# A change to a kernel

A Trainium2 kernel in raw Bass. Each change is traced through the code before it is run; then its result is given, and at the end why.

## The inputs

From the reference program:

~~~python
kernel_name = 'mk_seq_postln_d1_jaxref_r8_17b564'
~~~

The reference program's inputs, by name, type and shape:

~~~text
L0_attn_x: float32 [16, 512, 128]
L0_attn_Wz: float32 [128, 256]
L0_attn_Win: float32 [128, 648]
L0_attn_Wzg: float32 [256, 512]
L0_attn_Wout: float32 [512, 128]
L0_attn_dt_bias: float32 [8]
L0_attn_A_log: float32 [8]
L0_attn_D_param: float32 [8]
L0_ffn_P_w: float32 [64, 128]
L0_ffn_U1: float32 [12, 64]
L0_ffn_U2: float32 [12, 64]
L0_ffn_U3: float32 [12, 64]
L0_ffn_W1: float32 [12, 512, 128]
L0_ffn_W2: float32 [12, 128, 512]
L0_ffn_b2: float32 [12, 128]
~~~

## The kernel

This version passes the check below. Parts that the changes do not touch are left out, as marked.

~~~python
from contextlib import ExitStack
import numpy as np
import concourse.bass as bass
from concourse import mybir
F32 = mybir.dt.float32
F32R = mybir.dt.float32r
I32 = mybir.dt.int32
U32 = mybir.dt.uint32
ALU = mybir.AluOpType
ACT = mybir.ActivationFunctionType
AX = mybir.AxisListType
P = 128
D = 128
NB, T = 16, 512
NC = T // P
H, HD, NS = 8, 64, 64
NQ = H // 2
DI = H * HD
DZ = 2 * D
NK = DZ // P
E, TOPK = 12, 3
HID = 512
NH = HID // P
NG = E * D // T
EG = E // NG
NR = 3
B2ROW = 32
DTROW = 64
LOROW = 32
LN_EPS = 1e-5
MIX_USES = (
    [("xT", "xT", 1), ("dtB", "dt_raw", 1), ("BC", "BC", 1)]
    + [(f"z{k}", "silu", k + 1) for k in range(NK)]
    + [(f"X{c}", "Xd", c + 1) for c in range(NC)]
    + [(f"zg{q}", "zg", q + 1) for q in range(NQ)]
    + [("G", "Gm", 1), ("cum", "cumexp", 1), ("ends", "ends", 1)]
    + [(f"st{c}", "state", c + 1) for c in range(NC - 1)]
    + [("seg0", "segexp", 1)]
    + [u for q in range(NQ) for u in (
        (f"decb{q}", "decb", q + 1), (f"inter{q}", "inter", q + 1), (f"XT{q}", "skip", q + 1),
        (f"seg{2 * q + 1}", "segexp", 2 * q + 2), (f"seg{2 * q + 2}", "segexp", 2 * q + 3), (f"intra{q}", "y", q + 1))
       if u[0] != f"seg{2 * NQ}"]
    + [("out", "v", 1)]
)
MIX_USE = {u[0]: n for n, u in enumerate(MIX_USES)}
NX = 3
class Batch:
    def __init__(self, reg, off):
        self.reg, self.off = reg, off
    def prev(self):
        return Batch(self.reg, self.off - 1)
    def index(self):
        if self.reg is None:
            return self.off
        return self.reg + self.off if self.off else self.reg
class Product:
    def __init__(self, sem, name, n, step=1):
        self.sem, self.name, self.n, self.step = sem, name, n, step
        self.done = 0
def layer_program(nc, x, Wz, Win, Wzg, Wout, dt_bias, A_log, D_param, P_w, U1T, U2T, U3T, W1T, W2T, b2, out):
    ctx = ExitStack()
    with ctx:
        def sb(name, shape, dt=F32):
            return ctx.enter_context(nc.sbuf_tensor(name, shape, dt))
        w1_hi, w1_lo = sb("w1_hi", [P, E, HID], F32R), sb("w1_lo", [P, E, HID], F32R)
        w2_hi, w2_lo = sb("w2_hi", [P, NH, E * D], F32R), sb("w2_lo", [P, NH, E * D], F32R)
        wbc_hi, wbc_lo = sb("wbc_hi", [P, 2 * NS], F32R), sb("wbc_lo", [P, 2 * NS], F32R)
        wz_hi, wz_lo = sb("wz_hi", [P, DZ], F32R), sb("wz_lo", [P, DZ], F32R)
        wx_hi, wx_lo = sb("wx_hi", [P, DI], F32R), sb("wx_lo", [P, DI], F32R)
        wzg_hi, wzg_lo = sb("wzg_hi", [P, NK, DI], F32R), sb("wzg_lo", [P, NK, DI], F32R)
        wbdt = sb("wbdt", [P, P])
        wout = sb("wout", [P, NQ, D])
        router = sb("router", [P, P])
        b2_sb = sb("b2_sb", [NS, D])
        ident, upper = sb("ident", [P, P]), sb("upper", [P, P])
        strict_r = sb("strict_r", [P, P], F32R)
        pick_f, pick = sb("pick_f", [P, E]), sb("pick", [P, E], F32R)
        pairs = sb("pairs", [P, DI], F32R)
        iota_i, iota_e = sb("iota_i", [P, E], I32), sb("iota_e", [P, E])
        bias_b, neg_a, d_col = sb("bias_b", [P, H]), sb("neg_a", [P, H]), sb("d_col", [P, NQ])
        x_in = sb("x_in", [P, NC, D])
        xT = sb("xT", [P, T])
        xT_hi, xT_lo = sb("xT_hi", [P, T], F32R), sb("xT_lo", [P, T], F32R)
        BT, CT = sb("BT", [NS, T]), sb("CT", [NS, T])
        B_tok = sb("B_tok", [P, NC, NS])
        Xd = sb("Xd", [P, NC, DI])
        Ua_hi, Ua_lo = sb("Ua_hi", [P, T], F32R), sb("Ua_lo", [P, T], F32R)
        Gm = sb("Gm", [P, NC, P])
        Wt = sb("Wt", [P, 2, 2 * T])
        S = sb("S", [NS, NC - 1, DI])
        pw, ut = S[:, 0, 0:D], S[:, 0, D:2 * D]
        decb = sb("decb", [P, T])
        yt = sb("yt", [P, T])
        zg = sb("zg", [P, NQ, T])
        dt_s = sb("dt_s", [P, 6, NC * H])
        delta, a = sb("delta", [P, NC, H]), sb("a", [P, NC, H])
        a_hi, a_lo = sb("a_hi", [P, NC, H], F32R), sb("a_lo", [P, NC, H], F32R)
        ends = sb("ends", [P, (NC - 1) * H])
        total = sb("total", [NS, NC * H])
        silu = Wt[:, 0, :].rearrange("p (k t) -> p k t", k=NK)
        pairs_f = Wt[:, 1, 0:DI]
        strict = Wt[:, 0, 0:P]
        Xde = Wt[:, :, :].rearrange("p a b -> p (a b)")[:, 0:(NC - 1) * DI].rearrange("p (c n) -> p c n", c=NC - 1)
        rows = sb("rows", [P, T])
        rows_s = sb("rows_s", [P, T], F32R)
        fbuf = sb("fbuf", [P, 4, T])
        x1 = fbuf[:, 0, :].rearrange("p (c d) -> p c d", c=NC)
        x1T = fbuf[:, 1, :]
        acc = sb("acc", [P, NC, D])
        acc_odd = sb("acc_odd", [P, D])
        wide = [fbuf[:, 2, :], fbuf[:, 3, :]]
        sp_hi, sp_lo = sb("sp_hi", [P, NH, T], F32R), sb("sp_lo", [P, NH, T], F32R)
        lg = fbuf[:, 3, 0:NC * NR * E].rearrange("p (g e) -> p g e", e=E)
        mx = fbuf[:, 3, NC * NR * E:NC * NR * (E + 8)].rearrange("p (g e) -> p g e", e=8)
        ix = sb("ix", [P, NC * NR, 8], U32)
        hot = fbuf[:, 2, 0:TOPK * NC * NR * E].rearrange("p (k g e) -> p k g e", k=TOPK, g=NC * NR)
        ssum, srec = sb("ssum", [P, NC * NR]), sb("srec", [P, NC * NR])
        dw2_new, dw2 = sb("dw2_new", [P, NC, E]), sb("dw2", [P, NC, E])
        dwpad = sb("dwpad", [P, NC, DTROW])
        st6, mv, nrm = sb("st6", [P, NC, 6]), sb("mv", [P, NC, 2]), sb("nrm", [P, 6, NC])
        xb = [ctx.enter_context(nc.psum_tensor(f"mix_bank{n}", [P, T], F32)) for n in range(NX)]
        hb = [ctx.enter_context(nc.psum_tensor(f"exp_bank{n}", [P, T], F32)) for n in range(NH)]
        rb = ctx.enter_context(nc.psum_tensor("row_bank", [P, T], F32))
        prods = {}
        def product(name, n, step=1):
            prods[name] = Product(ctx.enter_context(nc.semaphore(name)), name, n, step)
        for name, n in dict(
            ps_xT=1, xT=1, xT_lo=1, ps_dtB=1, dt_raw=1, dt_v=15, dt_s=2, dt_q=1, a_split=1, ps_BC=1, BC=1,
            ps_z=NK, tanh=NK, silu=NK, silu_hi=NK, silu_lo=NK, ps_X=NC, Xd=NC, ps_zg=NQ, zg=NQ,
            ps_G=1, Gm=1, ps_cum=1, cumexp=1, cum_hi=1, cum_lo=1, ps_ends=1, ends=1, Xde=NC - 1,
            ps_st=NC - 1, state=NC - 1, st_tmp=NC - 2, ps_decb=NQ, decb=NQ, Ua=2 * NQ, Ua_lo=2 * NQ, ps_seg=2 * NQ, segexp=2 * NQ,
            W=2 * NQ, ps_inter=NQ, inter=NQ, ps_XT=NQ, skip=NQ, ps_intra=NQ, y=NQ, gated=NQ, ps_out=1, v=1,
            ln1_v=7, ln1_s=2, x1=1, ps_x1T=1, x1T=1, ps_lg=1, lg=1, rt_v=8, rt_s=1, dw=1, ps_dwT=1, dwT=1, dw_hi=1,
            dw_lo=1, ps_row=E, xw=E, xw_hi=E, xw_lo=E, ps_h=E - 1, ps_h_full=NH, gelu=NH, gelu_hi=NH, gelu_lo=NH // 2, gelu_lo_v=NH // 2, ps_b2=1, acc=1,
            ps_y=NC * NG, comb=NC * (E + 1), ln2_v=7, ln2_s=2, o=1,
        ).items():
            product(name, n)
        product("x_in", 1, 16)
        product("stored", 1, 16)
        sems = {n: ctx.enter_context(nc.semaphore("set_" + n)) for n in
                ("mix_w", "win", "wbdt", "small", "decay_par", "ring0", "ring1", "ring2", "ring3", "w_hi", "w_lo0", "w_lo1", "masks", "cast", "chain", "alog", "ps_r", "router", "pad")}
        waited = {}
        def wait(eng, name, b, k=None):
            p = prods[name]
            v = b.off * p.n * p.step + (p.n if k is None else k) * p.step
            seen = waited.setdefault(id(eng), {})
            if (b.reg is None and v <= 0) or seen.get(name, -10**9) >= v:
                return
            seen[name] = v
            eng.wait_ge(p.sem, v if b.reg is None else b.reg * (p.n * p.step) + v)
        def alone(eng):
            eng.nop(nofuse=True)
        def sig(name, ins):
            p = prods[name]
            p.done += 1
            ins.then_inc(p.sem, p.step)
        def link(eng, name, b, ins, count):
            count[0] += 1
            sig(name, ins)
            wait(eng, name, b, count[0])
        def mm3(ps, pairs, start=True, stop=True, before=lambda j: None):
            last = None
            n = len(pairs)
            for j, (s_hi, s_lo, m_hi, m_lo) in enumerate(pairs):
                before(j)
                nc.tensor.matmul(ps, s_hi, m_hi, start=start and j == 0, stop=False)
                nc.tensor.matmul(ps, s_hi, m_lo, start=False, stop=False)
                last = nc.tensor.matmul(ps, s_lo, m_hi, start=False, stop=stop and j == n - 1)
            return last
        def mix_bank(b, use):
            n = MIX_USE[use]
            if n >= NX:
                before, owner = n - NX, b
            else:
                before, owner = max(m for m in range(len(MIX_USES)) if m % NX == n), b.prev()
            _, reader, k = MIX_USES[before]
            wait(nc.tensor, reader, owner, k)
            return xb[n % NX]
        def bank_of(use):
            return xb[MIX_USE[use] % NX]
        tok = lambda c: slice(c * P, (c + 1) * P)
        PE, DVE, AC, PO, SP = nc.tensor, nc.vector, nc.scalar, nc.gpsimd, nc.sync
        NW = 2 * E
        RING = 4
# ... lines 185 to 187 left out
        def w_tile(k):
            if k < E:
                return W1T[:, k, :], w1_hi[:, k, :], w1_lo[:, k, :]
            kc, g = divmod(k - E, NG)
            cols = slice(g * T, (g + 1) * T)
            return W2T[kc * P:(kc + 1) * P, cols], w2_hi[:, kc, cols], w2_lo[:, kc, cols]
        def setup(eng):
            if eng is SP:
# ... lines 196 to 201 left out
                for k in range(NW):
                    if k == RING:
                        for j in range(2):
                            SP.dma_start(d_col[j * HD:(j + 1) * HD, :],
                                         D_param.rearrange("(q j) -> j q", j=2)[j, :].partition_broadcast(HD),
                                         allow_slow_non_contiguous=True).then_inc(sems["small"], 16)
                        SP.dma_start(wout[:, :, :], Wout.rearrange("(q p) n -> p q n", p=P)).then_inc(sems["small"], 16)
                        SP.dma_start(pw, P_w[:, :]).then_inc(sems["small"], 16)
                        SP.wait_ge(sems["pad"], 2)
                        for r, u in enumerate((U1T, U2T, U3T)):
                            SP.dma_start(ut[:, r * E:(r + 1) * E], u[:, :]).then_inc(sems["small"], 16)
                        SP.dma_start(b2_sb[B2ROW:B2ROW + E, :], b2[:, :]).then_inc(sems["small"], 16)
                    if k >= RING:
# ... lines 215 to 218 left out
            if eng is PO:
                PO.memset(wbdt[:, :], 0.0).then_inc(sems["pad"], 1)
                PO.memset(ut, 0.0).then_inc(sems["pad"], 1)
                for m, v in ((ident[:, :], 0.0), (upper[:, :], 1.0), (strict, 1.0)):
                    PO.memset(m, v).then_inc(sems["masks"], 1)
                PO.memset(pick_f[:, :], 0.0).then_inc(sems["masks"], 1)
                PO.memset(pairs_f, 0.0).then_inc(sems["masks"], 1)
                PO.memset(dwpad[:, :, :], 0.0).then_inc(sems["masks"], 1)
                PO.memset(decb[:, 0:P], 0.0).then_inc(sems["masks"], 1)
                PO.iota(iota_i[:, :], pattern=[[1, E]], base=0, channel_multiplier=0).then_inc(sems["masks"], 1)
                PO.wait_ge(sems["masks"], 8)
# ... lines 230 to 237 left out
                PO.affine_select(out=pairs_f, in_=pairs_f, compare_op=ALU.not_equal, fill=1.0, base=-DTROW,
                                 pattern=[[-1, H], [0, HD]], channel_multiplier=1).then_inc(sems["masks"], 1)
                PO.wait_ge(sems["masks"], 13)
                PO.affine_select(out=pick_f[:, :], in_=pick_f[:, :], compare_op=ALU.not_equal, fill=1.0, base=-LOROW,
                                 pattern=[[-1, E]], channel_multiplier=1).then_inc(sems["masks"], 1)
                PO.affine_select(out=pairs_f, in_=pairs_f, compare_op=ALU.not_equal, fill=1.0, base=-DTROW - LOROW,
                                 pattern=[[-1, H], [0, HD]], channel_multiplier=1).then_inc(sems["masks"], 1)
                PO.wait_ge(sems["decay_par"], 32)
                PO.wait_ge(sems["chain"], 4)
            if eng is DVE:
                DVE.wait_ge(sems["win"], 16)
                DVE.wait_ge(sems["pad"], 1)
                DVE.tensor_copy(wbdt[:, 0:NS], st_win[:, 0:NS]).then_inc(sems["wbdt"], 1)
                DVE.tensor_copy(wbdt[:, NS:NS + H], st_win[:, 2 * NS:2 * NS + H]).then_inc(sems["wbdt"], 1)
                win_parts = ((st_win[:, 0:2 * NS], wbc_hi[:, :], wbc_lo[:, :]), (st_win[:, 2 * NS + H:], wx_hi[:, :], wx_lo[:, :]))
                z_parts = ((st_wz, wz_hi[:, :], wz_lo[:, :]), (st_wzg, wzg_hi[:, :, :], wzg_lo[:, :, :]))
                for n, parts in enumerate((win_parts, z_parts)):
                    if n == 1:
                        DVE.wait_ge(sems["mix_w"], 32)
                        DVE.tensor_scalar(st_wzg, st_wzg, 0.5, None, ALU.mult).then_inc(sems["chain"], 1)
                        DVE.wait_ge(sems["chain"], 2)
                    for src, hi, _ in parts:
# ... lines 260 to 266 left out
                DVE.tensor_copy(pick[:, :], pick_f[:, :]).then_inc(sems["cast"], 1)
                DVE.tensor_copy(pairs[:, :], pairs_f).then_inc(sems["cast"], 1)
                DVE.tensor_copy(iota_e[:, :], iota_i[:, :]).then_inc(sems["cast"], 1)
                for c in range(NC):
                    DVE.tensor_copy(rows_s[:, tok(c)], decb[:, 0:P]).then_inc(sems["cast"], 1)
                DVE.wait_ge(sems["cast"], 8 + NC)
            if eng is PE:
                PE.wait_ge(sems["masks"], 15)
        def neg_a_ready(eng):
            if eng is AC:
                AC.wait_ge(sems["decay_par"], 32)
                AC.activation(neg_a[:, :], neg_a[:, :], ACT.Exp).then_inc(sems["alog"], 1)
            if eng is DVE:
                DVE.wait_ge(sems["alog"], 1)
                DVE.tensor_scalar(neg_a[:, :], neg_a[:, :], -1.0, None, ALU.mult).then_inc(sems["chain"], 1)
        def router_product(eng):
            if eng is PE:
                PE.wait_ge(sems["small"], 16 * 8)
                PE.wait_ge(sems["pad"], 2)
                PE.matmul(rb[:, 0:P], pw, ut, start=True, stop=True).then_inc(sems["ps_r"], 1)
            if eng is DVE:
                DVE.wait_ge(sems["ps_r"], 1)
                DVE.tensor_copy(router[:, :], rb[:, 0:P]).then_inc(sems["router"], 1)
        def split_expert_weights(eng, ks):
            for k in ks:
                _, hi, lo = w_tile(k)
                if eng is AC:
                    AC.wait_ge(sems[f"ring{k % RING}"], 16 * (k // RING + 1))
                    AC.copy(hi, fbuf[:, k % RING, :]).then_inc(sems["w_hi"], 1)
                if eng is (PO, DVE)[k % 2]:
                    eng.wait_ge(sems["w_hi"], k + 1)
                    eng.tensor_tensor(lo, fbuf[:, k % RING, :], hi.bitcast(F32), ALU.subtract).then_inc(sems[f"w_lo{k % 2}"], 1)
        def expert_weights_ready(eng):
            if eng in (PE, DVE, AC):
                eng.wait_ge(sems["w_lo0"], NW // 2)
                eng.wait_ge(sems["w_lo1"], NW // 2)
                eng.wait_ge(sems["w_hi"], NW)
            if eng is PE:
                eng.wait_ge(sems["router"], 1)
# ... lines 306 to 321 left out
        def mix_dt(eng, b):
# ... lines 323 to 331 left out
            if eng is AC:
                wait(AC, "ps_dtB", b)
                wait(AC, "ps_st", b.prev())
                AC.copy(B_tok[:, :, :], ps[:, :, 0:NS])
                wait(AC, "Xd", b.prev())
                sig("dt_raw", AC.copy(delta[:, :, :], ps[:, :, NS:NS + H]))
                wait(AC, "dt_v", b, 4)
                sig("dt_s", AC.activation(e, e, ACT.Exp))
                wait(AC, "dt_v", b, 5)
                sig("dt_s", AC.activation(m, u, ACT.Ln))
# ... lines 342 to 344 left out
            if eng is PO:
                n = [0]
                def step(ins):
                    link(PO, "dt_v", b, ins, n)
                    alone(PO)
                wait(PO, "dt_raw", b)
                step(PO.tensor_tensor(delta[:, :, :], delta[:, :, :], bias_b[:, :].unsqueeze(1).to_broadcast([P, NC, H]),
                                      ALU.add))
                step(PO.tensor_scalar(e, flat, 0.0, None, ALU.min))
                step(PO.tensor_scalar(flat, flat, 0.0, None, ALU.max))
                step(PO.tensor_tensor(e, e, flat, ALU.subtract))
                wait(PO, "dt_s", b, 1)
                alone(PO)
                step(PO.tensor_scalar(u, e, 1.0, None, ALU.add))
                step(PO.tensor_scalar(den, u, -1.0, None, ALU.add))
                step(PO.tensor_scalar(one, den, 0.0, None, ALU.is_equal))
                step(PO.tensor_tensor(den, den, one, ALU.add))
                wait(PO, "dt_q", b)
                step(PO.tensor_tensor(q, q, e, ALU.mult))
                wait(PO, "dt_s", b, 2)
                step(PO.tensor_tensor(q, q, m, ALU.mult))
                step(PO.tensor_tensor(one, one, e, ALU.mult))
                step(PO.tensor_tensor(q, q, one, ALU.add))
                step(PO.tensor_tensor(flat, flat, q, ALU.add))
                wait(PO, "ps_ends", b.prev())
                wait(PO, "Ua", b.prev())
                wait(PO, "Ua_lo", b.prev())
                step(PO.tensor_tensor(a[:, :, :], delta[:, :, :], neg_a[:, :].unsqueeze(1).to_broadcast([P, NC, H]), ALU.mult))
                step(PO.tensor_copy(a_hi[:, :, :], a[:, :, :]))
                sig("a_split", PO.tensor_tensor(a_lo[:, :, :], a[:, :, :], a_hi[:, :, :].bitcast(F32), ALU.subtract))
        def mix_bc(eng, b):
            if eng is PE:
                wait(PE, "xT_lo", b)
                ps = mix_bank(b, "BC")
                sig("ps_BC", mm3(ps[:, :], [(wbc_hi[:, :], wbc_lo[:, :], xT_hi[:, :], xT_lo[:, :])]))
            if eng is AC:
                wait(AC, "ps_BC", b)
                wait(AC, "ps_G", b.prev())
                wait(AC, "ps_inter", b.prev())
                AC.copy(BT[:, :], bank_of("BC")[0:NS, :])
                sig("BC", AC.copy(CT[:, :], bank_of("BC")[NS:2 * NS, :]))
        def mix_load_next(eng, b):
            if eng is SP:
                wait(SP, "ps_xT", b)
                wait(SP, "x1", b)
                sig("x_in", SP.dma_start(x_in[:, :, :], x_rows(Batch(b.reg, b.off + 1))))
        def x_rows(b):
            return x[b.index()].rearrange("(c p) d -> p c d", p=P) if b.reg is None else \
                x[bass.ds(b.index(), 1), :, :].rearrange("o (c p) d -> p (o c) d", p=P)
        def out_rows(b):
            return out[b.index()].rearrange("(c p) d -> p c d", p=P) if b.reg is None else \
                out[bass.ds(b.index(), 1), :, :].rearrange("o (c p) d -> p (o c) d", p=P)
        def mix_z(eng, b):
            for k in range(NK):
                if eng is PE:
                    wait(PE, "xT_lo", b)
                    ps = mix_bank(b, f"z{k}")
                    w = slice(k * P, (k + 1) * P)
                    sig("ps_z", mm3(ps[:, :], [(wz_hi[:, w], wz_lo[:, w], xT_hi[:, :], xT_lo[:, :])]))
                if eng is AC:
                    wait(AC, "ps_z", b, k + 1)
                    wait(AC, "ps_intra", b.prev())
                    sig("tanh", AC.activation(silu[:, k, :], bank_of(f"z{k}")[:, :], ACT.Tanh, scale=0.5))
                if eng is DVE:
                    wait(DVE, "tanh", b, k + 1)
                    sig("silu", DVE.scalar_tensor_tensor(silu[:, k, :], silu[:, k, :], 1.0, bank_of(f"z{k}")[:, :],
                                                         ALU.add, ALU.mult))
        def mix_silu_split(eng, b):
            for k in range(NK):
                if eng is AC:
                    wait(AC, "silu", b, k + 1)
                    wait(AC, "ps_y", b.prev().prev())
                    sig("silu_hi", AC.copy(sp_hi[:, k, :], silu[:, k, :]))
                if eng is PO:
                    wait(PO, "silu_hi", b, k + 1)
                    sig("silu_lo", PO.tensor_tensor(sp_lo[:, k, :], silu[:, k, :], sp_hi[:, k, :].bitcast(F32),
                                                    ALU.subtract))
        def mix_X(eng, b, cs):
            for c in cs:
                if eng is PE:
                    ps = mix_bank(b, f"X{c}")
                    sig("ps_X", mm3(ps[:, :], [(xT_hi[:, tok(c)], xT_lo[:, tok(c)], wx_hi[:, :], wx_lo[:, :])]))
                if eng is DVE:
                    wait(DVE, "ps_X", b, c + 1)
                    wait(DVE, "ps_intra", b.prev())
                    wait(DVE, "a_split", b)
                    sig("Xd", DVE.tensor_tensor(
                        Xd[:, c, :].rearrange("p (h n) -> p h n", h=H),
                        bank_of(f"X{c}")[:, :].rearrange("p (h n) -> p h n", h=H),
                        delta[:, c, :].unsqueeze(2).to_broadcast([P, H, HD]), ALU.mult))
        def mix_zg(eng, b):
            for q in range(NQ):
                if eng is PE:
                    wait(PE, "silu_lo", b)
                    ps = mix_bank(b, f"zg{q}")
                    w = slice(q * P, (q + 1) * P)
                    sig("ps_zg", mm3(ps[:, :], [(wzg_hi[:, k, w], wzg_lo[:, k, w], sp_hi[:, k, :], sp_lo[:, k, :])
                                                for k in range(NK)]))
                if eng is AC:
                    wait(AC, "ps_zg", b, q + 1)
                    wait(AC, "ps_out", b.prev())
                    sig("zg", AC.copy(zg[:, q, :], bank_of(f"zg{q}")[:, :]))
        def mix_scores(eng, b):
            if eng is PE:
                wait(PE, "BC", b)
                ps = mix_bank(b, "G")
                for c in range(NC):
                    last = PE.matmul(ps[:, tok(c)], BT[:, tok(c)], CT[:, tok(c)], start=True, stop=True)
                sig("ps_G", last)
                wait(PE, "a_split", b)
                ps = mix_bank(b, "cum")
                for c in range(1, NC):
                    last = PE.matmul(ps[DTROW:DTROW + H, tok(c - 1)], a[:, c, :], upper[:, :], start=True, stop=True)
                sig("ps_cum", last)
                ps = mix_bank(b, "ends")
                for part, first in ((a_hi, True), (a_lo, False)):
                    PE.matmul(ps[:, 0:(NC - 1) * H], strict_r[:, :], part[:, 0:NC - 1, :].rearrange("p c h -> p (c h)"),
                              start=first, stop=not first)
                sig("ps_ends", PE.matmul(ps[0:NS, 64:64 + NC * H], upper[:, P - 1:P].to_broadcast([P, NS]), a[:, :, :].rearrange("p c h -> p (c h)"),
                                         start=True, stop=True))
            R = slice(DTROW, DTROW + H)
            cols = (NC - 1) * P
            if eng is DVE:
                wait(DVE, "ps_G", b)
                wait(DVE, "W", b.prev())
                sig("Gm", DVE.tensor_tensor(Gm[:, :, :], bank_of("G")[:, :].rearrange("p (c t) -> p c t", c=NC),
                                            upper[:, :].unsqueeze(1).to_broadcast([P, NC, P]), ALU.mult))
                wait(DVE, "cumexp", b)
                wait(DVE, "ps_decb", b.prev())
                sig("cum_hi", DVE.tensor_copy(rows_s[R, 0:cols], rows[R, 0:cols]))
                wait(DVE, "cum_hi", b)
                sig("cum_lo", DVE.tensor_tensor(rows_s[DTROW + LOROW:DTROW + LOROW + H, 0:cols], rows[R, 0:cols],
                                                rows_s[R, 0:cols].bitcast(F32), ALU.subtract))
            if eng is AC:
                wait(AC, "ps_cum", b)
                wait(AC, "cum_lo", b.prev())
                sig("cumexp", AC.activation(rows[R, 0:cols], bank_of("cum")[R, 0:cols], ACT.Exp))
                wait(AC, "ps_ends", b)
                wait(AC, "Xde", b.prev())
                wait(AC, "state", b.prev())
                AC.activation(ends[:, :], bank_of("ends")[:, 0:(NC - 1) * H], ACT.Exp)
                sig("ends", AC.activation(total[:, :], bank_of("ends")[0:NS, 64:64 + NC * H], ACT.Exp))
            if eng is PO:
                for c in range(NC - 1):
                    wait(PO, "ends", b)
                    wait(PO, "Xd", b, c + 1)
                    wait(PO, "silu_lo", b)
                    sig("Xde", PO.tensor_tensor(
                        Xde[:, c, :].rearrange("p (h n) -> p h n", h=H), Xd[:, c, :].rearrange("p (h n) -> p h n", h=H),
                        ends[:, c * H:(c + 1) * H].unsqueeze(2).to_broadcast([P, H, HD]), ALU.mult))
        def mix_states(eng, b):
            for c in range(NC - 1):
                if eng is PE:
                    wait(PE, "Xde", b, c + 1)
                    ps = mix_bank(b, f"st{c}")
                    sig("ps_st", PE.matmul(ps[0:NS, :], B_tok[:, c, :], Xde[:, c, :], start=True, stop=True))
                if eng is DVE:
                    wait(DVE, "ps_st", b, c + 1)
                    wait(DVE, "ps_inter", b.prev())
                    if c == 0:
                        sig("state", DVE.tensor_copy(S[:, 0, :], bank_of("st0")[0:NS, :]))
                    else:
                        wait(DVE, "state", b, c)
                        sig("st_tmp", DVE.tensor_tensor(
                            S[:, c, :].rearrange("p (h n) -> p h n", h=H),
                            S[:, c - 1, :].rearrange("p (h n) -> p h n", h=H),
                            total[:, c * H:(c + 1) * H].unsqueeze(2).to_broadcast([NS, H, HD]), ALU.mult))
                        wait(DVE, "st_tmp", b, c)
                        sig("state", DVE.tensor_tensor(S[:, c, :], S[:, c, :], bank_of(f"st{c}")[0:NS, :], ALU.add))
        def mix_mask(eng, b, u, both=PO):
            HF = NC // 2
            q, f = divmod(u, 2)
            shape = [P, HF, 2, P]
            for on, name, dst, src in ((PO, "Ua", Ua_hi, a_hi), (both, "Ua_lo", Ua_lo, a_lo)):
                if eng is on:
                    wait(on, "a_split", b)
                    wait(on, "ps_seg", b if u else b.prev(), u if u else None)
                    sig(name, on.tensor_tensor(dst[:, :].rearrange("p (c j t) -> p c j t", c=HF, j=2),
                                               upper[:, :].unsqueeze(1).unsqueeze(1).to_broadcast(shape),
                                               src[:, f * HF:(f + 1) * HF, 2 * q:2 * q + 2].bitcast(F32).unsqueeze(3)
                                               .to_broadcast(shape), ALU.mult))
        def mix_decay(eng, b, u, lo_on=PO):
            q, f = divmod(u, 2)
            HF = NC // 2
            cs = slice(f * HF, (f + 1) * HF)
            half = slice(f * T, (f + 1) * T)
            if eng is PE:
                wait(PE, "Ua", b, u + 1)
                wait(PE, "Ua_lo", b, u + 1)
                ps = mix_bank(b, f"seg{u}")
                PE.matmul(ps[:, :], strict_r[:, :], Ua_hi[:, :], start=True, stop=False)
                sig("ps_seg", PE.matmul(ps[:, :], strict_r[:, :], Ua_lo[:, :], start=False, stop=True))
            if u + 1 < 2 * NQ:
                mix_mask(eng, b, u + 1, lo_on)
            if eng is AC:
                wait(AC, "ps_seg", b, u + 1)
                wait(AC, "ps_st", b)
                if q >= 2:
                    wait(AC, "ps_intra", b, q - 1)
                sig("segexp", AC.activation(Wt[:, q % 2, half], bank_of(f"seg{u}")[:, :], ACT.Exp))
            if eng is DVE:
                wait(DVE, "segexp", b, u + 1)
                wv = Wt[:, q % 2, half].rearrange("p (c j t) -> p c j t", c=HF, j=2)
                sig("W", DVE.tensor_tensor(wv, wv, Gm[:, cs, :].unsqueeze(2).to_broadcast([P, HF, 2, P]), ALU.mult))
        def mix_skip(eng, b, q):
            R = slice(DTROW, DTROW + LOROW + H)
            cols = (NC - 1) * P
            if eng is PE:
                wait(PE, "cum_lo", b)
                ps = mix_bank(b, f"decb{q}")
                sig("ps_decb", PE.matmul(ps[:, 0:cols], pairs[R, q * P:(q + 1) * P], rows_s[R, 0:cols], start=True, stop=True))
                wait(PE, "state", b)
                ps = mix_bank(b, f"inter{q}")
                for c in range(1, NC):
                    last = PE.matmul(ps[:, tok(c)], S[:, c - 1, q * P:(q + 1) * P], CT[:, tok(c)], start=True, stop=True)
                sig("ps_inter", last)
                ps = mix_bank(b, f"XT{q}")
                w = slice(q * P, (q + 1) * P)
                sig("ps_XT", mm3(ps[:, :], [(wx_hi[:, w], wx_lo[:, w], xT_hi[:, :], xT_lo[:, :])]))
            if eng is AC:
                wait(AC, "ps_decb", b, q + 1)
                wait(AC, "skip", b if q else b.prev(), q if q else None)
                sig("decb", AC.copy(decb[:, P:T], bank_of(f"decb{q}")[:, 0:cols]))
            if eng is DVE:
                wait(DVE, "ps_inter", b, q + 1)
                wait(DVE, "decb", b, q + 1)
                sig("inter", DVE.tensor_tensor(decb[:, P:T], bank_of(f"inter{q}")[:, P:T], decb[:, P:T], ALU.mult))
                wait(DVE, "ps_XT", b, q + 1)
                wait(DVE, "inter", b, q + 1)
                wait(DVE, "gated", b if q else b.prev(), q if q else None)
                sig("skip", DVE.scalar_tensor_tensor(yt[:, :], bank_of(f"XT{q}")[:, :], d_col[:, q:q + 1], decb[:, :],
                                                     ALU.mult, ALU.add))
        def mix_intra(eng, b, q):
            if eng is PE:
                wait(PE, "W", b, 2 * q + 2)
                ps = mix_bank(b, f"intra{q}")
                for c in range(NC):
                    for j in range(2):
                        h = 2 * q + j
                        at = (c * 2 + j) * P
                        last = PE.matmul(ps[j * HD:(j + 1) * HD, tok(c)], Xd[:, c, h * HD:(h + 1) * HD],
                                         Wt[:, q % 2, at:at + P], start=True, stop=True)
                sig("ps_intra", last)
            if eng is DVE:
                wait(DVE, "ps_intra", b, q + 1)
                wait(DVE, "skip", b, q + 1)
                sig("y", DVE.tensor_tensor(yt[:, :], bank_of(f"intra{q}")[:, :], yt[:, :], ALU.add))
                wait(DVE, "y", b, q + 1)
                wait(DVE, "zg", b, q + 1)
                sig("gated", DVE.tensor_tensor(zg[:, q, :], yt[:, :], zg[:, q, :], ALU.mult))
        def mix_out(eng, b):
            if eng is PE:
                wait(PE, "gated", b)
                ps = mix_bank(b, "out")
                for c in range(NC):
                    for q in range(NQ):
                        last = PE.matmul(ps[:, tok(c)], zg[:, q, tok(c)], wout[:, q, :], start=(q == 0), stop=(q == NQ - 1))
                sig("ps_out", last)
            if eng is DVE:
                wait(DVE, "ps_out", b)
                sig("v", DVE.tensor_tensor(x_in[:, :, :], bank_of("out")[:, :].rearrange("p (c d) -> p c d", c=NC),
                                           x_in[:, :, :], ALU.add))
        def norm_stats(eng, b, pre, src):
            veps, lnv, r0 = (nrm[:, k, :] for k in range(3))
# ... lines 609 to 618 left out
            if eng is AC:
# ... lines 620 to 622 left out
                sig(pre + "_s", AC.activation(r0, lnv, ACT.Exp, scale=-0.5))
        def norm_apply(eng, b, pre, src, dst, done, before_write):
            veps, lnv, r0, t0, t1, rstd = (nrm[:, k, :] for k in range(6))
            if eng is DVE:
# ... lines 627 to 639 left out
        def route_norm(eng, b):
            if eng is DVE:
                wait(DVE, "v", b)
            norm_stats(eng, b, "ln1", x_in)
            norm_apply(eng, b, "ln1", x_in, x1, "x1", lambda: wait(DVE, "acc", b.prev()))
        def route_transpose(eng, b):
            if eng is PE:
                wait(PE, "x1", b)
                wait(PE, "acc", b.prev())
                for c in range(NC):
                    last = PE.transpose(rb[:, tok(c)], x1[:, c, :], ident[:, :])
                sig("ps_x1T", last)
            if eng is AC:
                wait(AC, "ps_x1T", b)
                wait(AC, "xw", b.prev())
                sig("x1T", AC.copy(x1T, rb[:, :]))
# ... lines 656 to 668 left out
        def route_weights(eng, b):
            NGR = NC * NR
# ... lines 671 to 724 left out
        def expert_prep(eng, b, e):
            expert_row(eng, b, e)
            expert_split(eng, b, e)
# ... lines 728 to 792 left out
        def expert_b2(eng, b):
            R = slice(B2ROW, B2ROW + E)
# ... lines 795 to 805 left out
        def expert_out(eng, b, c, gs=range(NG)):
# ... lines 807 to 816 left out
                    def gelu_ready(k):
                        if m == 0:
                            wait(PE, ("gelu_lo", "gelu_lo_v")[k % 2], b, k // 2 + 1)
# ... lines 820 to 837 left out
        def expert_norm_stats(eng, b):
            if eng is DVE:
                wait(DVE, "comb", b)
            norm_stats(eng, b, "ln2", acc)
        def expert_norm(eng, b):
            norm_apply(eng, b, "ln2", acc, acc, "o", lambda: None)
            store(eng, b)
        def store(eng, b):
            if eng is SP:
                wait(SP, "o", b)
                sig("stored", SP.dma_start(out_rows(b), acc[:, :, :]))
        def experts(eng, b, es, ahead):
            for e in es:
                while ahead[0] <= min(e + 2, E - 1):
                    expert_prep(eng, b, ahead[0])
                    ahead[0] += 1
                expert_in(eng, b, e)
        def body(eng, b, front_next, norm_before=True):
            p, nxt = b.prev(), Batch(b.reg, b.off + 1)
            ahead = [4]
# ... lines 858 to 992 left out
        def _(eng):
            program(SP)
        @block.tensor
        def _(eng):
            program(PE)
        @block.vector
        def _(eng):
            program(DVE)
        @block.scalar
        def _(eng):
            program(AC)
        @block.gpsimd
        def _(eng):
            program(PO)
# ... lines 1007 to 1009 left out
def kernel(L0_attn_x, L0_attn_Wz, L0_attn_Win, L0_attn_Wzg, L0_attn_Wout, L0_attn_dt_bias, L0_attn_A_log,
# ... lines 1011 to 1024 left out
    aps = [nc.dram_tensor("in_" + k, v.shape, mybir.dt.from_np(v.dtype), kind="ExternalInput").ap() for k, v in arrays.items()]
    res = nc.dram_tensor("result", (NB, T, D), F32, kind="ExternalOutput").ap()
# ... lines 1027 to 1030 left out
~~~

## The check

Each version is built for the chip and then run in the instruction-level simulator with its race detector on. The run must end, and the outputs must be finite and agree with the reference within bounds. A version can fail by a data race, a semaphore race, a deadlock, NaN or inf, wrong values, a read of memory that it has not written, or a refusal by the build. The simulator fills memory that was never written with NaN and refuses most reads of bytes that still belong to an earlier tile.

## Change 1, to the kernel above

~~~diff
--- before.py
+++ after.py
@@ -33,17 +33,19 @@
     + [(f"z{k}", "silu", k + 1) for k in range(NK)]
     + [(f"X{c}", "Xd", c + 1) for c in range(NC)]
     + [(f"zg{q}", "zg", q + 1) for q in range(NQ)]
-    + [("G", "Gm", 1), ("cum", "cumexp", 1), ("ends", "ends", 1)]
-    + [(f"st{c}", "state", c + 1) for c in range(NC - 1)]
+    + [("G0", "Gm", 1), ("G1", "Gm", 1), ("cum", "cumexp", 1), ("ends", "ends", 1)]
+    + [("st01", "state", 2), ("st2", "state", 3)]
     + [("seg0", "segexp", 1)]
     + [u for q in range(NQ) for u in (
-        (f"decb{q}", "decb", q + 1), (f"inter{q}", "inter", q + 1), (f"XT{q}", "skip", q + 1),
+        (f"decb{q}", "inter", q + 1), (f"XT{q}", "skip", q + 1), (f"inter{q}", "inter", q + 1),
         (f"seg{2 * q + 1}", "segexp", 2 * q + 2), (f"seg{2 * q + 2}", "segexp", 2 * q + 3), (f"intra{q}", "y", q + 1))
        if u[0] != f"seg{2 * NQ}"]
     + [("out", "v", 1)]
 )
 MIX_USE = {u[0]: n for n, u in enumerate(MIX_USES)}
 NX = 3
+def half(c):
+    return slice(c // (NC // 2) * NS, c // (NC // 2) * NS + NS)
 class Batch:
     def __init__(self, reg, off):
         self.reg, self.off = reg, off
@@ -81,14 +83,14 @@
         x_in = sb("x_in", [P, NC, D])
         xT = sb("xT", [P, T])
         xT_hi, xT_lo = sb("xT_hi", [P, T], F32R), sb("xT_lo", [P, T], F32R)
-        BT, CT = sb("BT", [NS, T]), sb("CT", [NS, T])
+        BT, CT = sb("BT", [P, T]), sb("CT", [P, T])
         B_tok = sb("B_tok", [P, NC, NS])
         Xd = sb("Xd", [P, NC, DI])
         Ua_hi, Ua_lo = sb("Ua_hi", [P, T], F32R), sb("Ua_lo", [P, T], F32R)
         Gm = sb("Gm", [P, NC, P])
         Wt = sb("Wt", [P, 2, 2 * T])
-        S = sb("S", [NS, NC - 1, DI])
-        pw, ut = S[:, 0, 0:D], S[:, 0, D:2 * D]
+        S = sb("S", [P, NC - 1, DI])
+        pw, ut = S[0:P_w.shape[0], 0, 0:D], S[0:P_w.shape[0], 0, D:2 * D]
         decb = sb("decb", [P, T])
         yt = sb("yt", [P, T])
         zg = sb("zg", [P, NQ, T])
@@ -96,7 +98,7 @@
         delta, a = sb("delta", [P, NC, H]), sb("a", [P, NC, H])
         a_hi, a_lo = sb("a_hi", [P, NC, H], F32R), sb("a_lo", [P, NC, H], F32R)
         ends = sb("ends", [P, (NC - 1) * H])
-        total = sb("total", [NS, NC * H])
+        total = sb("total", [P, NC * H])
         silu = Wt[:, 0, :].rearrange("p (k t) -> p k t", k=NK)
         pairs_f = Wt[:, 1, 0:DI]
         strict = Wt[:, 0, 0:P]
@@ -128,7 +130,7 @@
             ps_xT=1, xT=1, xT_lo=1, ps_dtB=1, dt_raw=1, dt_v=15, dt_s=2, dt_q=1, a_split=1, ps_BC=1, BC=1,
             ps_z=NK, tanh=NK, silu=NK, silu_hi=NK, silu_lo=NK, ps_X=NC, Xd=NC, ps_zg=NQ, zg=NQ,
             ps_G=1, Gm=1, ps_cum=1, cumexp=1, cum_hi=1, cum_lo=1, ps_ends=1, ends=1, Xde=NC - 1,
-            ps_st=NC - 1, state=NC - 1, st_tmp=NC - 2, ps_decb=NQ, decb=NQ, Ua=2 * NQ, Ua_lo=2 * NQ, ps_seg=2 * NQ, segexp=2 * NQ,
+            ps_st=2, state=NC - 1, st_tmp=NC - 2, ps_decb=NQ, decb=NQ, Ua=2 * NQ, Ua_lo=2 * NQ, ps_seg=2 * NQ, segexp=2 * NQ,
             W=2 * NQ, ps_inter=NQ, inter=NQ, ps_XT=NQ, skip=NQ, ps_intra=NQ, y=NQ, gated=NQ, ps_out=1, v=1,
             ln1_v=7, ln1_s=2, x1=1, ps_x1T=1, x1T=1, ps_lg=1, lg=1, rt_v=8, rt_s=1, dw=1, ps_dwT=1, dwT=1, dw_hi=1,
             dw_lo=1, ps_row=E, xw=E, xw_hi=E, xw_lo=E, ps_h=E - 1, ps_h_full=NH, gelu=NH, gelu_hi=NH, gelu_lo=NH // 2, gelu_lo_v=NH // 2, ps_b2=1, acc=1,
@@ -381,8 +383,11 @@
                 wait(AC, "ps_BC", b)
                 wait(AC, "ps_G", b.prev())
                 wait(AC, "ps_inter", b.prev())
-                AC.copy(BT[:, :], bank_of("BC")[0:NS, :])
-                sig("BC", AC.copy(CT[:, :], bank_of("BC")[NS:2 * NS, :]))
+                for c0 in range(0, NC, NC // 2):
+                    cols = slice(c0 * P, (c0 + NC // 2) * P)
+                    AC.copy(BT[half(c0), cols], bank_of("BC")[0:NS, cols])
+                    last = AC.copy(CT[half(c0), cols], bank_of("BC")[NS:2 * NS, cols])
+                sig("BC", last)
         def mix_load_next(eng, b):
             if eng is SP:
                 wait(SP, "ps_xT", b)
@@ -447,9 +452,9 @@
         def mix_scores(eng, b):
             if eng is PE:
                 wait(PE, "BC", b)
-                ps = mix_bank(b, "G")
-                for c in range(NC):
-                    last = PE.matmul(ps[:, tok(c)], BT[:, tok(c)], CT[:, tok(c)], start=True, stop=True)
+                ps = mix_bank(b, "G0"), mix_bank(b, "G1")
+                for c in (0, 2, 1, 3):
+                    last = PE.matmul(ps[c // 2][:, tok(c)], BT[half(c), tok(c)], CT[half(c), tok(c)], start=True, stop=True)
                 sig("ps_G", last)
                 wait(PE, "a_split", b)
                 ps = mix_bank(b, "cum")
@@ -460,15 +465,18 @@
                 for part, first in ((a_hi, True), (a_lo, False)):
                     PE.matmul(ps[:, 0:(NC - 1) * H], strict_r[:, :], part[:, 0:NC - 1, :].rearrange("p c h -> p (c h)"),
                               start=first, stop=not first)
-                sig("ps_ends", PE.matmul(ps[0:NS, 64:64 + NC * H], upper[:, P - 1:P].to_broadcast([P, NS]), a[:, :, :].rearrange("p c h -> p (c h)"),
+                sig("ps_ends", PE.matmul(ps[:, 64:64 + NC * H], upper[:, P - 1:P].to_broadcast([P, P]), a[:, :, :].rearrange("p c h -> p (c h)"),
                                          start=True, stop=True))
             R = slice(DTROW, DTROW + H)
             cols = (NC - 1) * P
             if eng is DVE:
                 wait(DVE, "ps_G", b)
                 wait(DVE, "W", b.prev())
-                sig("Gm", DVE.tensor_tensor(Gm[:, :, :], bank_of("G")[:, :].rearrange("p (c t) -> p c t", c=NC),
-                                            upper[:, :].unsqueeze(1).to_broadcast([P, NC, P]), ALU.mult))
+                for n, g in enumerate(("G0", "G1")):
+                    cs = slice(n * NC // 2, (n + 1) * NC // 2)
+                    last = DVE.tensor_tensor(Gm[:, cs, :], bank_of(g)[:, :].rearrange("p (c t) -> p c t", c=NC)[:, cs, :],
+                                             upper[:, :].unsqueeze(1).to_broadcast([P, NC // 2, P]), ALU.mult)
+                sig("Gm", last)
                 wait(DVE, "cumexp", b)
                 wait(DVE, "ps_decb", b.prev())
                 sig("cum_hi", DVE.tensor_copy(rows_s[R, 0:cols], rows[R, 0:cols]))
@@ -483,7 +491,7 @@
                 wait(AC, "Xde", b.prev())
                 wait(AC, "state", b.prev())
                 AC.activation(ends[:, :], bank_of("ends")[:, 0:(NC - 1) * H], ACT.Exp)
-                sig("ends", AC.activation(total[:, :], bank_of("ends")[0:NS, 64:64 + NC * H], ACT.Exp))
+                sig("ends", AC.activation(total[:, :], bank_of("ends")[:, 64:64 + NC * H], ACT.Exp))
             if eng is PO:
                 for c in range(NC - 1):
                     wait(PO, "ends", b)
@@ -493,24 +501,28 @@
                         Xde[:, c, :].rearrange("p (h n) -> p h n", h=H), Xd[:, c, :].rearrange("p (h n) -> p h n", h=H),
                         ends[:, c * H:(c + 1) * H].unsqueeze(2).to_broadcast([P, H, HD]), ALU.mult))
         def mix_states(eng, b):
-            for c in range(NC - 1):
-                if eng is PE:
-                    wait(PE, "Xde", b, c + 1)
-                    ps = mix_bank(b, f"st{c}")
-                    sig("ps_st", PE.matmul(ps[0:NS, :], B_tok[:, c, :], Xde[:, c, :], start=True, stop=True))
-                if eng is DVE:
-                    wait(DVE, "ps_st", b, c + 1)
+            if eng is PE:
+                for use, cs in (("st01", (0, 1)), ("st2", (2,))):
+                    ps = mix_bank(b, use)
+                    for c in cs:
+                        wait(PE, "Xde", b, cs[-1] + 1)
+                        last = PE.matmul(ps[half(c + 1), :], B_tok[:, c, :], Xde[:, c, :], start=True, stop=True)
+                    sig("ps_st", last)
+            if eng is DVE:
+                for c in range(NC - 1):
+                    ps = bank_of("st2" if c == 2 else "st01")[half(c + 1), :]
+                    wait(DVE, "ps_st", b, 2 if c == 2 else 1)
                     wait(DVE, "ps_inter", b.prev())
                     if c == 0:
-                        sig("state", DVE.tensor_copy(S[:, 0, :], bank_of("st0")[0:NS, :]))
+                        sig("state", DVE.tensor_copy(S[half(1), 0, :], ps))
                     else:
                         wait(DVE, "state", b, c)
                         sig("st_tmp", DVE.tensor_tensor(
-                            S[:, c, :].rearrange("p (h n) -> p h n", h=H),
-                            S[:, c - 1, :].rearrange("p (h n) -> p h n", h=H),
-                            total[:, c * H:(c + 1) * H].unsqueeze(2).to_broadcast([NS, H, HD]), ALU.mult))
+                            S[half(c + 1), c, :].rearrange("p (h n) -> p h n", h=H),
+                            S[half(c), c - 1, :].rearrange("p (h n) -> p h n", h=H),
+                            total[half(c), c * H:(c + 1) * H].unsqueeze(2).to_broadcast([NS, H, HD]), ALU.mult))
                         wait(DVE, "st_tmp", b, c)
-                        sig("state", DVE.tensor_tensor(S[:, c, :], S[:, c, :], bank_of(f"st{c}")[0:NS, :], ALU.add))
+                        sig("state", DVE.tensor_tensor(S[half(c + 1), c, :], S[half(c + 1), c, :], ps, ALU.add))
         def mix_mask(eng, b, u, both=PO):
             HF = NC // 2
             q, f = divmod(u, 2)
@@ -551,16 +563,18 @@
             cols = (NC - 1) * P
             if eng is PE:
                 wait(PE, "cum_lo", b)
-                ps = mix_bank(b, f"decb{q}")
-                sig("ps_decb", PE.matmul(ps[:, 0:cols], pairs[R, q * P:(q + 1) * P], rows_s[R, 0:cols], start=True, stop=True))
-                wait(PE, "state", b)
-                ps = mix_bank(b, f"inter{q}")
-                for c in range(1, NC):
-                    last = PE.matmul(ps[:, tok(c)], S[:, c - 1, q * P:(q + 1) * P], CT[:, tok(c)], start=True, stop=True)
-                sig("ps_inter", last)
+                psd = mix_bank(b, f"decb{q}")
+                PE.matmul(psd[:, 0:cols], pairs[R, q * P:(q + 1) * P], rows_s[R, 0:cols], start=True, stop=True)
                 ps = mix_bank(b, f"XT{q}")
                 w = slice(q * P, (q + 1) * P)
                 sig("ps_XT", mm3(ps[:, :], [(wx_hi[:, w], wx_lo[:, w], xT_hi[:, :], xT_lo[:, :])]))
+                wait(PE, "state", b)
+                ps = mix_bank(b, f"inter{q}")
+                for c, dst in ((2, ps[:, tok(2)]), (1, psd[:, cols:T]), (3, ps[:, tok(3)])):
+                    last = PE.matmul(dst, S[half(c), c - 1, q * P:(q + 1) * P], CT[half(c), tok(c)], start=True, stop=True)
+                    if c == 1:
+                        sig("ps_decb", last)
+                sig("ps_inter", last)
             if eng is AC:
                 wait(AC, "ps_decb", b, q + 1)
                 wait(AC, "skip", b if q else b.prev(), q if q else None)
@@ -568,7 +582,8 @@
             if eng is DVE:
                 wait(DVE, "ps_inter", b, q + 1)
                 wait(DVE, "decb", b, q + 1)
-                sig("inter", DVE.tensor_tensor(decb[:, P:T], bank_of(f"inter{q}")[:, P:T], decb[:, P:T], ALU.mult))
+                DVE.tensor_tensor(decb[:, P:2 * P], bank_of(f"decb{q}")[:, cols:T], decb[:, P:2 * P], ALU.mult)
+                sig("inter", DVE.tensor_tensor(decb[:, 2 * P:T], bank_of(f"inter{q}")[:, 2 * P:T], decb[:, 2 * P:T], ALU.mult))
                 wait(DVE, "ps_XT", b, q + 1)
                 wait(DVE, "inter", b, q + 1)
                 wait(DVE, "gated", b if q else b.prev(), q if q else None)
~~~

### Trace

1. Hunks in diff order.
   - `MIX_USES`: G becomes G0/G1, three state uses become st01/st2, XT moves ahead of inter, and the decb bank's reader becomes `inter`. A module-level `half(c)` is added.
   - `BT`, `CT`, `S`, `total` go to 128 partitions, and `pw`/`ut` are limited to `P_w.shape[0]` rows.
   - `ps_st` goes from 3 to 2.
   - `mix_bc`: four copies into partition halves.
   - `mix_scores`: scores in two banks, `Gm` in two DVE ops, `total` on 128 rows.
   - `mix_states`: two banks, outputs by half.
   - `mix_skip`: PE order is decb, XT, inter, with chunk 1 of inter placed in the decb bank. DVE uses two multiplies.

2. Bank table. Indices are xT 0, dtB 1, BC 2, z 3-4, X 5-8, zg 9-12, G0 13, G1 14, cum 15, ends 16, st01 17, st2 18, seg0 19. For q=0: decb0 20, XT0 21, inter0 22, seg1 23, seg2 24, intra0 25. For q=1: 26 to 31. For q=3: decb3 38, XT3 39, inter3 40, seg7 41, intra3 42. Then out 43. The total is 44, as before, so the wrap to the next batch still lands on intra3, out and seg7 for banks 0, 1 and 2.

3. Who frees each bank?
   - G0 waits zg 2, G1 waits zg 3, cum waits zg 4.
   - ends waits Gm 1 (from G0), st01 waits Gm 1 (from G1), st2 waits cumexp 1, seg0 waits `ends` 1.
   - decb0 waits state 2, which covers both halves of st01. XT0 waits state 3. inter0 waits segexp 1.
   - seg1 waits inter 1, seg2 waits skip 1, intra0 waits inter 1.
   - decb1 waits segexp 2, XT1 waits segexp 3, inter1 waits y 1.
   
   Each named reader is the last one of its bank. For decb0 the readers are AC (`decb`) and DVE (`inter`), and DVE waits `decb` q+1 before `inter`, so `inter` covers both.

4. Can the new waits form a cycle? In `mix_scores` PE waits for Gm before `ends`. DVE's Gm needs only `ps_G`, already signalled by PE, and W of the previous batch. AC's cumexp needs `ps_cum`, issued before `ends`. No cycle there. In `mix_skip`, AC's decb copy now waits for the chunk-1 matmul, behind `wait(PE, "state", b)` and inter's bank wait. For q=0 that bank wait is segexp 1, and for q=1 it is y 1, which needs intra0 and skip 1. In table order these belong to earlier calls, and y 1 does not need decb1. seg1's wait on inter 1 also points back to `mix_skip(0)`. The body's call order is left out; the table order is what the rotation is written for.

5. `mix_bc` halves. c0=0: `half(0)` is 0:64, cols 0:256. c0=2: `half(2)` is 64:128, cols 256:512. Sources are PSUM rows 0:64 for B and 64:128 for C. The copies take 64 partitions starting at 0 or 64; the old CT copy also crossed partitions. Only the last copy signals `BC`; ScalarE is strict FIFO and the earlier copies precede it. The overwrite waits on `ps_G` and `ps_inter` of the previous batch cover every reader of BT and CT.

6. Row tiles in the scores. K=64 at partitions 0 or 64 gives different row tiles, and the Trainium skill's PSUM page warns that two row tiles writing one bank together collide. Order (0, 2, 1, 3): c=0 is rows 0 to G0, c=2 is rows 64 to G1, c=1 is rows 0 to G0, c=3 is rows 64 to G1. Each bank sees one row tile. The following cum matmul has K=128 and another bank.

7. Does Gm read the written columns? For n=0, `cs` is 0:2, columns 0:256 of G0. For n=1, `cs` is 2:4, columns 256:512 of G1. `tok(c)` writes exactly those. The broadcast shape [P, 2, P] agrees with both.

8. `total`. The stationary `to_broadcast([P, P])` is 128x128, the moving operand is [128, 32], and the output is columns 64:96 on 128 partitions. Its `start=True` clears bits for the bank, but the ends sums in columns 0:24 are already finished and data is not cleared. AC then fills all of `total[:, :]`. Both halves hold the same sums.

9. States.
   - st01: c=0 writes `half(1)` = 0:64, c=1 writes `half(2)` = 64:128; st2: c=2 writes `half(3)` = 64:128. K=128 throughout, so only column tiles differ, in disjoint quadrants.
   - DVE c=0 waits ps_st 1, which follows both st01 matmuls, and copies 0:64.
   - c=1: inputs `S[0:64, 0]` and `total[0:64]`, output `S[64:128, 1]`. c=2: inputs `S[64:128, 1]` and `total[64:128]`, output `S[64:128, 2]`.
   
   The two SBUF inputs always share a start, so the quadrant rule holds. The add uses S and PSUM at 64:128. ps_st totals 2 per batch, matching full-count waits `wait(AC, "ps_st", b)` and the one on `b.prev()`. No unwritten half of S is read.

10. `mix_skip` on PE. decb has K=40 at partition 64 into psd columns 0:384. Three full-K XT matmuls follow into another bank, so the row-64 decb matmul does not sit directly beside the row-0 one on psd. Then c=2: `S[64:128, 1]`, `CT[64:128]` to inter's bank. c=1: `S[0:64, 0]`, `CT[0:64]` to psd 384:512. c=3: rows 64 to inter's bank. Each pair matches in partitions and no bank receives two row tiles at once. The c=1 start clears psd's bits, but decb needs no more accumulation and its data stays.

11. PSUM sharing in psd. Could AC read psd while PE writes it? `ps_decb` is raised on the c=1 matmul, the last write to psd, and TensorE completes matmuls in order. c=3 goes to the other bank. Could DVE collide with AC? DVE reads psd only after `wait(DVE, "decb", b, q + 1)`. That closes it.

12. Values. decb columns P:T hold the decay for chunks 1 to 3, copied from psd 0:384. The chunk 1 product uses psd 384:512 with decb P:2P; chunks 2 and 3 use inter's 2P:T. Columns P:2P of inter's bank, no longer written, are no longer read. The first multiply has no increment, but the second follows on the same engine and writes disjoint columns; skip waits on `inter`.

13. Moved XT signal. Does any printed wait use `ps_XT` for BT, CT, S or rows_s? These use `ps_inter`, `ps_G` and `ps_decb` explicitly. The xT overwrite in mix_x is left out, but XT still signals after its own reads.

14. Names and space. `half` as a local slice exists only inside `mix_decay`, which never calls it. Printed uses of "G" and "st0" are all replaced. A tensor with fewer partitions reserves the same bytes on all 128, so space does not grow. `pw` was 64 rows, the height loaded from P_w, so the slice keeps the old region and router product.

15. Weighing. No fault is found in banks, counts, halves or arithmetic. The riskiest new access is inter's chunk 1 in the decb bank, read by two engines; it closes with `sig("ps_decb", last)` at c == 1 and DVE's wait on `decb`. What remains is the call order in the unseen body. The forecast is a pass.

Verdict before the run: it passes the check (chance of passing: 85 in 100).

### Result

The version failed with a data race.

~~~text
PsumBankConflict: PSUM bank conflict (core 0): PE WRITE(mix_bank2) and the earlier PE WRITE(mix_bank2) both use PSUM bank 2, partitions 0-31, and nothing orders them: the earlier instruction is PE instruction #70 and engine PE is only synchronized with PE instructions through #69. PSUM collision: two Tensor Engine matmuls from different row tiles (stationary operands at SBUF partitions 64 and 0, tiling mode 64x128) write the same PSUM bank quadrant (partitions 0-127 and 0-127) without ordering. The PE array runs different row tiles of one tiling mode concurrently; on trn2 this is NRT error 1004 (PSUM_COLLISION) at 4 or more fp32 columns per matmul and silently wrong sums at 1-2 columns.
Prior Instruction I-292 :  PE Matmult wait:S[state]>=2 out=[dt.float32@mix_bank2_set:[[512, 128], [1, 384]]] in=[dt.float32r@rows_s_set+32768:[[512, 40], [1, 384]], dt.float32r@pairs_set+32768:[[512, 40], [1, 128]]] start_tensor_calc=True stop_tensor_calc=True tile_size=(64, 128) tile_position=(64, 0) 
Current Instruction I-299 :  PE Matmult out=[dt.float32@mix_bank2_set+384:[[512, 128], [1, 128]]] in=[dt.float32@CT_set+128:[[512, 64], [1, 128]], dt.float32@S_set:[[1536, 64], [1, 128]]] start_tensor_calc=True stop_tensor_calc=True tile_size=(64, 128) tile_position=(0, 0)  update:S[ps_decb]++1
~~~

## Trying a fix

The message names two writes to mix_bank2: the earlier is I-292, PE instruction #70, the `decb` matmul from `pairs[R, ...]` at partition 64; the current is I-299, chunk 1 of inter, from `S[half(1), 0, ...]` at partition 0. Both run in mode 64x128, so they are different row tiles. PE is only synchronized through #69. The XT matmuls between them give queue order, which the detector does not count as completion, so step 10 trusted a gap that the detector does not credit. The change's `psd[:, cols:T]` set this off, because `half(1)` starts at 0. A repair can be one row tile per bank, or a wait or an explicit drain. Swapping the halves in `half` puts chunk 1 at 64 beside `decb`, while chunks 2 and 3 share row 0 in the inter bank, with no new semaphore. G0 and G1 each keep one row tile.

~~~diff
--- before.py
+++ after.py
@@ -46,5 +46,5 @@
 NX = 3
 def half(c):
-    return slice(c // (NC // 2) * NS, c // (NC // 2) * NS + NS)
+    return slice(P - NS - c // (NC // 2) * NS, P - c // (NC // 2) * NS)
 class Batch:
     def __init__(self, reg, off):
~~~

`half` now gives 64:128 for chunks 0 and 1 and 0:64 for chunks 2 and 3. Both psd writes then use row tile 64. `BT`, `CT`, `S`, `total` and the state banks all index through `half`, so operands still match, and every DVE input pair shares its start. Counts and space are unchanged. The remaining risk is the left-out call order, since `ps_decb` now follows the state and inter bank waits; a deadlock there seems unlikely. Chance of passing: 86 in 100.

The patched version passed the check.

The pass bears out the cause. The patch cures the fault: both writes to psd now come from partition 64, and the inter bank is written from partition 0 alone. It adds no wait and gives up no part of the change: neighbouring matmuls in `mix_skip` and `mix_scores` still alternate halves. No other place to mend shows in the printed lines. The patched version was not run on a chip.

## Why change 1 failed

The rule is in the message and in the Trainium skill's PSUM page: two row tiles of one tiling mode may not write one bank and quadrant at the same time, and software must synchronize them. It goes by bank and quadrant, so the disjoint columns 0:384 and 384:512 do not help. Without a wait or a shared row tile a chip may be exposed; whether this pair would overlap behind three full-K XT matmuls is not run. Before the change, decb and inter used separate banks.

The trace in hindsight. Step 10 went wrong. It saw the two start partitions on psd and still closed with "does not sit directly beside the row-0 one on psd" and "no bank receives two row tiles at once". Between different row tiles of one tiling mode that write one bank and quadrant, the detector counts only a wait on a completion or an explicit drain as ordering the writes. The printed code has none here: `ps_decb` is raised by the c == 1 matmul itself, and the chain behind `wait(PE, "state", b)` goes through DVE and the state matmuls, all issued before the decb matmul in table order. The bank waits of XT and inter also reach only matmuls that come earlier in that order. The call order itself is in left-out lines, but the message puts PE's synchronization at #69, one instruction short of the decb matmul. The patched version needs no such wait, because its two writers of psd share a row tile.

Step 11 relies on "TensorE completes matmuls in order" for the readers of psd. The skill states that order and the message does not dispute it, but it does not keep two row tiles from writing one bank at the same time.

Step 6 applied the right test to the score matmuls, one row tile for each bank, and no run reported a fault there. Step 15 named the chunk 1 access as riskiest but closed it only for its readers.

To carry over. When a change packs a second matmul into a PSUM bank and quadrant, compare the operands' start partitions of all its PE writers; if small-K row tiles of one tiling mode differ, move them to one row tile or to separate banks, or look for an explicit drain between them or a PE wait that can pass only after the earlier matmul has completed, directly or through another engine, since disjoint columns and matmuls in between are neither.
